# A change to a kernel

A Trainium2 kernel in raw Bass. Each change is traced through the code before it is run; then its result is given, and at the end why.

## The inputs

The reference program's inputs, by name, type and shape:

~~~text
x: float32 [16, 128, 256]
ctx_2048: float32 [16, 128, 256]
mask_Bx1xSxS_fk0: float32 [16, 1, 128, 128]
g_xattn: float32 [2]
g_ffn: float32 [2]
L0_xattn_theta_w: float32 [64, 128]
L0_xattn_theta_b: float32 [64]
L0_xattn_phi_w: float32 [64, 128]
L0_xattn_phi_b: float32 [64]
L0_xattn_g_w: float32 [64, 128]
L0_xattn_g_b: float32 [64]
L0_xattn_ln_gamma: float32 [64, 256]
L0_xattn_ln_beta: float32 [64, 256]
L0_xattn_out_w: float32 [128, 64]
L0_xattn_out_b: float32 [128]
L0_ffn_gate_w: float32 [64, 256]
L0_ffn_w_gate: float32 [64, 256, 176]
L0_ffn_w_up: float32 [64, 256, 176]
L0_ffn_w_down: float32 [64, 176, 256]
L0_ffn_sw_gate: float32 [256, 352]
L0_ffn_sw_up: float32 [256, 352]
L0_ffn_sw_down: float32 [352, 256]
L1_xattn_Wq: float32 [256, 256]
L1_xattn_Wk: float32 [256, 256]
L1_xattn_Wv: float32 [256, 256]
L1_xattn_Wo: float32 [256, 256]
L1_xattn_gate: float32 [1, 32, 1, 1]
L1_ffn_gate_weight: float32 [8, 256]
L1_ffn_w1: float32 [8, 256, 256]
L1_ffn_w2: float32 [8, 256, 256]
~~~

## The kernel

This version passes the check below. Parts that the changes do not touch are left out, as marked.

~~~python
import concourse.bass as bass
from concourse import mybir
from contextlib import ExitStack
import numpy as np
F32 = mybir.dt.float32
BF16 = mybir.dt.bfloat16
U32 = mybir.dt.uint32
I32 = mybir.dt.int32
ACT = mybir.ActivationFunctionType
ALU = mybir.AluOpType
AX = mybir.AxisListType
P = 128
B, S, H = 16, 128, 256
TOK = B * S
HC = H // P
# ... lines 16 to 23 left out
E2, CAP2 = 8, 320
SLOTS2 = E2 * CAP2
CH2 = [(0, 128), (128, 128), (256, 64)]
# ... lines 27 to 32 left out
class Count:
    def __init__(self):
        self.n = 0
    def one(self):
        self.n += 1
        return 1
    def restart(self):
        n, self.n = self.n, 0
        return n
# ... lines 42 to 47 left out
    for _ in range(3):
# ... lines 49 to 54 left out
def build(nc, x, ctx, ctxT, mask, gates, theta_w, theta_b, phi_w, phi_b, g_w, g_b, gamma, beta, out_w, out_b,
# ... lines 56 to 58 left out
    rows2 = nc.dram_tensor("rows2", [SLOTS2, H], F32, kind="Internal").ap()
    youts = nc.dram_tensor("youts", [SLOTS2 + 1, H], F32, kind="Internal").ap()
    with ExitStack() as whole:
        def sb(name, shape, dt=F32, where=whole):
            return where.enter_context(nc.sbuf_tensor(name, shape, dt))
        def sem(name):
            return whole.enter_context(nc.semaphore(name))
        pb = [whole.enter_context(nc.psum_tensor(f"bank{i}", [P, 512], F32)) for i in range(8)]
        X = sb("X", [P, B, H])
        idn = sb("idn", [P, P])
        upr = sb("upr", [P, P], BF16)
        ones_b = sb("ones_b", [P, P], BF16)
        tanh_g = sb("tanh_g", [P, 4])
# ... lines 72 to 78 left out
        slot_g = sb("slot_g", [P, B], U32)
        wt2 = sb("wt2", [P, B])
        dve_done, pool_done = sem("dve_done"), sem("pool_done")
# ... lines 82 to 89 left out
        with ExitStack() as ph:
# ... lines 91 to 126 left out
            before = sb("before", [P, W1 + 1, E1], BF16, where=ph)
# ... lines 128 to 138 left out
            with nc.Block() as block:
                @block.sync
                def _(sp):
# ... lines 142 to 177 left out
                def _(pool):
                    gp, did = nc.gpsimd, Count()
# ... lines 180 to 202 left out
                            pool.sem_inc(s["h_ready"], 1)
# ... lines 204 to 206 left out
                def _(act):
                    sc = nc.scalar
# ... lines 209 to 236 left out
                def _(dve):
# ... lines 238 to 255 left out
                    with dve.Fori(0, NIT) as it:
# ... lines 257 to 284 left out
                        for p in range(W1):
# ... lines 286 to 290 left out
                            v.scalar_tensor_tensor(st2[:, p, 1:2], st2[:, p, 0:1], st2[:, p, 0:1], st2[:, p, 1:2], ALU.mult, ALU.add).then_inc(dve_done, did.one())
                            dve.wait_ge(dve_done, did.n)
                            dve.sem_inc(s["st2_ready"], 1)
                        for p in range(W1):
# ... lines 295 to 299 left out
                            v.tensor_scalar(mvv[0:LAT, p:p + 1], mvv[0:LAT, p:p + 1], -1.0, EPS, ALU.mult, ALU.add).then_inc(dve_done, did.one())
# ... lines 301 to 306 left out
                        for p in range(W1):
                            dve.wait_ge(s["w_ready"], it * W1 + p + 1)
                            xb = X[:, bass.ds(it * W1 + p, 1), :]
                            v.scalar_tensor_tensor(xn[p][:, :], bank_b[p][:, 0:H], ob[:, 0:1], CX[:, bass.ds(it * W1 + p, 1), :].rearrange("p a h -> p (a h)"), ALU.add, ALU.add).then_inc(dve_done, did.one())
                            dve.wait_ge(dve_done, did.n)
                            v.scalar_tensor_tensor(xb.rearrange("p a h -> p (a h)"), xn[p][:, :], tanh_g[:, 0:1], xb.rearrange("p a h -> p (a h)"), ALU.mult, ALU.add).then_inc(dve_done, did.one())
# ... lines 313 to 322 left out
                        for p in range(W1):
                            dve.wait_ge(s["lg_ready"], it * W1 + p + 1)
                            v.tensor_reduce(nmax[:, p, 0:1], bank_b[p][:, 448:512], axis=AX.X, op=ALU.max, negate=True).then_inc(dve_done, did.one())
                            dve.wait_ge(dve_done, did.n)
                            dve.sem_inc(s["lnm_ready"], 1)
                        for p in range(W1):
# ... lines 329 to 342 left out
                            v.tensor_reduce(mf[:, :], eq[:, :, :].rearrange("p k e -> p e k"), axis=AX.X, op=ALU.add).then_inc(dve_done, did.one())
# ... lines 344 to 347 left out
                            v.tensor_tensor(before[:, p + 1, :], before[:, p, :], mb[:, p, :], ALU.add).then_inc(dve_done, did.one())
# ... lines 349 to 367 left out
                        for p in range(W1):
                            dve.wait_ge(s["ix_ready"], it * W1 + p + 1)
                            v.tensor_tensor(idx1f[:, :], idx1f[:, :], bank_b[p][:, 384:400], ALU.add).then_inc(dve_done, did.one())
# ... lines 371 to 373 left out
                        for p in range(W1):
                            dve.wait_ge(s["dn_ready"], it * W1 + p + 1)
                            xb = X[:, bass.ds(it * W1 + p, 1), :].rearrange("p a h -> p (a h)")
                            v.scalar_tensor_tensor(xb, bank_a[p][:, 0:H], tanh_g[:, 2:3], xb, ALU.mult, ALU.add).then_inc(dve_done, did.one())
# ... lines 378 to 380 left out
                        dve.sem_inc(dve_done, -did.restart())
# ... lines 382 to 384 left out
                    dve.sem_inc(dve_done, -did.restart())
                @block.tensor
                def _(pe):
# ... lines 388 to 390 left out
                    with pe.Fori(0, NIT) as it:
# ... lines 392 to 421 left out
                        for p in range(W1):
                            pe.wait_ge(s["h_ready"], it * W1 + p + 1)
                            t.matmul(bank_b[p][:, 0:H], ow[:, :], hh[p][:, :], start=True, stop=True).then_inc(s["w_ready"], 1)
                        for p in range(W1):
# ... lines 426 to 428 left out
                            last.then_inc(s["xt_ready"], 1)
# ... lines 430 to 459 left out
        with ExitStack() as ph:
# ... lines 461 to 469 left out
            slots_in = [sem(f"slots_in{q}") for q in range(2)]
            names = ["slots_free", "st_ready", "xsT_sb", "ug_ready", "silu_ready", "hm_ready", "ht_ready", "hT_sb", "y_ready", "y_taken"]
            s = {n: sem("e_" + n) for n in names}
            with nc.Block() as block:
                @block.sync
                def _(sp):
                    sp.dma_start(qrt[:, :], quarter).then_inc(consts_in, 16)
                    with sp.Fori(1, N2 // R2) as it:
                        for r in range(R2):
                            sp.wait_ge(experts_free, (it - 1) * R2 + r + 1)
                            sp.dma_start(wgu_sb[r][:, :, :, :], w_gu[:, bass.ds((it * R2 + r) * 4, 4), :, :]).then_inc(experts_in[r], 16)
                            sp.dma_start(wd_sb[r][:, :, :, :], w_d[:, bass.ds((it * R2 + r) * 4, 4), :, :]).then_inc(experts_in[r], 16)
                @block.gpsimd
                def _(pool):
                    gp, did = nc.gpsimd, Count()
                    for _ in range(2):
                        pool.sem_inc(s["slots_free"], 1)
                    with pool.Fori(0, N2 // R2) as it:
                        for r in range(R2):
                            q = r % 2
                            pool.wait_ge(s["slots_free"], it * R2 + r + 1)
                            gp.tensor_copy(idxc[q][:, :], idx1[:, bass.ds(it * R2 + r, 1)]).then_inc(pool_done, did.one())
                            pool.wait_ge(pool_done, did.n)
                            pool.indirect_dma_start(xs[q][:, :], None, rows1, bass.IndirectOffsetOnAxis(ap=idxc[q][:, :], axis=0),
                                                    bounds_check=TOK, oob_is_err=False).then_inc(slots_in[q], 16)
                        pool.wait_ge(pool_done, did.n)
                        pool.sem_inc(pool_done, -did.restart())
                @block.scalar
                def _(act):
                    sc = nc.scalar
                    with act.Fori(0, N2 // R2) as it:
                        for r in range(R2):
                            q, n = r % 2, it * R2 + r + 1
                            act.wait_ge(s["st_ready"], n)
                            sc.activation(xsT[q][:, :, :], pb[q][:, 0:H], ACT.Copy).then_inc(s["xsT_sb"], 1)
                            act.wait_ge(s["ug_ready"], n)
                            sc.activation(hm[q][:, :], pb[2 + q][:, 0:I1], ACT.Silu).then_inc(s["silu_ready"], 1)
                            act.wait_ge(s["ht_ready"], n)
                            sc.activation(hT[q][:, :, :], pb[4 + q][0:I1H, 0:2 * P], ACT.Copy).then_inc(s["hT_sb"], 1)
                @block.vector
                def _(dve):
                    v, did = nc.vector, Count()
                    dve.wait_ge(consts_in, 16 * 18)
                    with dve.Fori(0, N2 // R2) as it:
                        for r in range(R2):
                            q, n = r % 2, it * R2 + r + 1
                            dve.wait_ge(slots_in[q], it * 32 + (r // 2 + 1) * 16)
                            v.tensor_tensor(w4[:, q, :], xs[q][:, bass.ds(H + (it * R2 + r) * 4, 4)], qrt[:, :], ALU.mult).then_inc(dve_done, did.one())
                            dve.wait_ge(dve_done, did.n)
                            v.tensor_reduce(ws[:, q:q + 1], w4[:, q, :], axis=AX.X, op=ALU.add).then_inc(dve_done, did.one())
# ... lines 520 to 523 left out
                            v.tensor_tensor(hm[q][:, :], hm[q][:, :], pb[2 + q][:, I1:2 * I1], ALU.mult).then_inc(dve_done, did.one())
                            dve.wait_ge(dve_done, did.n)
                            dve.sem_inc(s["hm_ready"], 1)
                            dve.wait_ge(s["y_ready"], n)
                            v.tensor_scalar(yy[q][:, :], pb[6 + q][:, 0:H], ws[:, q:q + 1], None, ALU.mult).then_inc(dve_done, did.one())
                            dve.wait_ge(dve_done, did.n)
                            for k in range(3):
                                part = parts[:, bass.ds(it * R2 + r, 1), k, :].rearrange("p a h -> p (a h)")
# ... lines 532 to 538 left out
                        dve.sem_inc(dve_done, -did.restart())
                @block.tensor
                def _(pe):
                    t = nc.tensor
                    with pe.Fori(0, N2 // R2) as it:
                        for r in range(R2):
                            q, n = r % 2, it * R2 + r + 1
                            pe.wait_ge(slots_in[q], it * 32 + (r // 2 + 1) * 16)
                            for c in range(HC):
                                last = t.transpose(pb[q][:, c * P:(c + 1) * P], xs[q][:, c * P:(c + 1) * P], idn[:, :])
# ... lines 549 to 551 left out
                            for c in range(HC):
                                for e in range(4):
                                    last = t.matmul(pb[2 + q][32 * e:32 * e + 32, 0:2 * I1], xsT[q][:, c, 32 * e:32 * e + 32],
                                                    wgu_sb[r][:, e, c, :], start=c == 0, stop=c == HC - 1)
                            last.then_inc(s["ug_ready"], 1)
                            pe.wait_ge(s["hm_ready"], n)
                            for c in range(2):
                                last = t.transpose(pb[4 + q][0:I1H, c * P:(c + 1) * P], hm[q][:, c * I1H:(c + 1) * I1H], idn[:, :])
                            last.then_inc(s["ht_ready"], 1)
                            pe.wait_ge(s["hT_sb"], n)
                            for c in range(2):
                                for e in range(4):
                                    last = t.matmul(pb[6 + q][32 * e:32 * e + 32, 0:H], hT[q][:, c, 32 * e:32 * e + 32],
                                                    wd_sb[r][:, e, c, :], start=c == 0, stop=c == 1)
                            last.then_inc(s["y_ready"], 1)
# ... lines 567 to 572 stand in the diff
            g2w = sb("g2w", [P, HC, E2], where=ph)
            cosv, sinv = (sb(n, [P, HD], where=ph) for n in ("cosv", "sinv"))
            grp = sb("grp", [P, 4], where=ph)
            hg = sb("hg", [P, NH], where=ph)
            iota_t = sb("iota_t", [P, P], where=ph)
            onehot = sb("onehot", [P, N2, P], BF16, where=ph)
            cT = [sb(f"cT{p}", [P, HC, P], where=ph) for p in range(2)]
            mk = [sb(f"mk{p}", [P, P], where=ph) for p in range(2)]
            xn = sb("xc", [P, H], where=ph)
            xT = sb("xcT", [P, H + E2], where=ph)
            qk = sb("qk", [P, 2, NH, HD], where=ph)
# ... lines 584 to 605 left out
            i8 = sb("i8c", [P, 8], U32, where=ph)
            sm = sb("sm", [P, 16], where=ph)
            e8, m8, c8, pe8, n8 = (sb(n, [P, E2], where=ph) for n in ("e8", "m8", "c8", "pe8", "n8"))
            m8b = sb("m8b", [P, E2], BF16, where=ph)
            before2 = sb("before2", [P, E2], BF16, where=ph)
            sl = [sb(f"sl{p}", [P, 1], U32, where=ph) for p in range(2)]
# ... lines 612 to 618 left out
            s = {n: sem("c_" + n) for n in names}
            ctx_in = [sem(f"ctx_in{p}") for p in range(2)]
            xn4_out = [sem(f"xn4_out{p}") for p in range(2)]
            kd_in = [sem(f"kd_in{p}") for p in range(2)]
            score = pb[0:4]
            trp, otb, mb_ = pb[4], pb[5:7], pb[7]
# ... lines 625 to 630 left out
            with nc.Block() as block:
                @block.sync
                def _(sp):
# ... lines 634 to 637 left out
                    sp.dma_start(hg[:, :], hgate.rearrange("(a n) -> a n", a=1).to_broadcast([P, NH])).then_inc(consts_in, 16)
                    for p in range(2):
                        sp.sem_inc(s["cin_free"], 1)
                    def load(b, p):
                        sp.wait_ge(s["cin_free"], b + 1)
                        sp.dma_start(cT[p][:, :, :], ctxT[bass.ds(b, 1), :, :, :].rearrange("a p c t -> p (a c) t")).then_inc(ctx_in[p], 16)
                        sp.dma_start(mk[p][:, :], mask[bass.ds(b, 1), :, :].rearrange("a p k -> p (a k)")).then_inc(ctx_in[p], 16)
                    def spread_keys(b, p):
                        for a in (1, 0):
                            sp.wait_ge(s["kb_ready"], b * 2 + 2 - a)
                            for g in range(4):
# ... lines 649 to 654 stand in the diff
                        load(it * 2, 0)
                        spread_keys(it * 2 - 1, 1)
                        load(it * 2 + 1, 1)
                        spread_keys(it * 2, 0)
                    spread_keys(B - 1, 1)
                @block.gpsimd
                def _(pool):
                    gp, did = nc.gpsimd, Count()
                    gp.iota(iota_t[:, :], [[1, P]], base=0, channel_multiplier=0, allow_small_or_imprecise_dtypes=True).then_inc(pool_done, did.one())
                    for p in range(2):
                        for a in range(2):
                            gp.memset(vv[p][a][:, :, :], 0.0).then_inc(pool_done, did.one())
                    pool.wait_ge(pool_done, did.n)
                    for p in range(2):
                        for a in range(2):
                            gp.memset(vv[p][a][:, :, HD:HD + 1], 1.0).then_inc(pool_done, did.one())
# ... lines 671 to 674 left out
                    def which_slots():
                        for j in range(N2):
                            gp.tensor_scalar(onehot[:, j, :], iota_t[:, :], idx1f[:, j:j + 1], None, ALU.is_equal).then_inc(pool_done, did.one())
                        pool.wait_ge(pool_done, did.n)
                        gp.tensor_scalar(iota_t[:, :], iota_t[:, :], float(P), None, ALU.add).then_inc(pool_done, did.one())
                        pool.wait_ge(pool_done, did.n)
                        pool.sem_inc(s["one_ready"], 1)
                    def rope(b):
# ... lines 683 to 686 left out
                        gp.tensor_tensor(r4[:, :, 0:hf], q4[:, :, hf:HD], sinv[:, 0:hf].unsqueeze(1).to_broadcast([P, 2 * NH, hf]), ALU.mult).then_inc(pool_done, did.one())
                        gp.tensor_tensor(r4[:, :, hf:HD], q4[:, :, 0:hf], sinv[:, hf:HD].unsqueeze(1).to_broadcast([P, 2 * NH, hf]), ALU.mult).then_inc(pool_done, did.one())
                        pool.wait_ge(pool_done, did.n)
                        gp.tensor_tensor(q4, q4, cosv[:, :].unsqueeze(1).to_broadcast([P, 2 * NH, HD]), ALU.mult).then_inc(pool_done, did.one())
                        pool.wait_ge(pool_done, did.n)
                        gp.tensor_tensor(q4, q4, r4, ALU.add).then_inc(pool_done, did.one())
                        pool.wait_ge(pool_done, did.n)
                        pool.sem_inc(s["rope_ready"], 1)
                    def keys(b, a, spread):
# ... lines 696 to 702 left out
                        for c in range(HC):
                            gp.tensor_tensor(kb[a][:, c, :, :], kT[:, a, c, :].unsqueeze(1).to_broadcast([P, 4, P]),
# ... lines 705 to 707 left out
                    def scatter(b, p):
                        pool.wait_ge(s["sl_ready"], b + 1)
                        pool.sem_inc(pool_passed, 1)
                        pool.indirect_dma_start(rows2, bass.IndirectOffsetOnAxis(ap=sl[p][:, :], axis=0), xn4[p][:, :], None,
# ... lines 712 to 736 left out
                    pool.sem_inc(pool_done, -did.restart())
                    with pool.Fori(*LOOP) as b:
# ... lines 739 to 741 left out
                        pool.sem_inc(pool_done, -did.restart())
# ... lines 743 to 745 left out
                    pool.sem_inc(pool_done, -did.restart())
                @block.scalar
                def _(act):
                    sc = nc.scalar
                    act.wait_ge(consts_in, CONSTS3)
                    sc.activation(hg[:, :], hg[:, :], ACT.Tanh).then_inc(hgate_made, 1)
                    act.wait_ge(s["buffers_made"], 1)
                    def hook(k, b, p, has1, end1, end2):
                        if end2 and k == 2:
                            act.wait_ge(s["x4T_ready"], b - 1)
                            sc.activation(x4T[:, :, :], mb_[:, 0:H], ACT.Copy).then_inc(s["x4T_sb"], 1)
                        if end2 and k == 5:
                            act.wait_ge(s["ln_ready"], b - 1)
                            sc.activation(e8[:, :], c8[:, :], ACT.Exp, bias=sm[:, 0:1], accum_out=sm[:, 1:2]).then_inc(s["e8_ready"], 1)
# ... lines 760 to 764 left out
                        if has1 and k == 7:
                            act.wait_ge(s["qk_ready"], b + 2)
                            sc.activation(qk[:, :, :, :], mb_[:, :], ACT.Copy).then_inc(s["qk_sb"], 1)
                        if has1 and k == 8:
                            act.wait_ge(s["ka_ready"], b + 2)
                            sc.activation(ak[:, :], mb_[:, 0:H], ACT.Copy)
                            sc.activation(vv[1 - p][1][:, :, 0:HD], mb_[:, H:2 * H].rearrange("p (h d) -> p h d", d=HD), ACT.Copy).then_inc(s["ka_sb"], 1)
                        if has1 and k == 9:
                            act.wait_ge(s["v_ready"], b + 2)
                            sc.activation(vv[1 - p][0][:, :, 0:HD], mb_[:, 0:H].rearrange("p (h d) -> p h d", d=HD), ACT.Copy)
                            sc.activation(kT[:, 1, :, :], mb_[:, H:2 * H], ACT.Copy).then_inc(s["v_sb"], 1)
                        if has1 and k == 10:
                            act.wait_ge(s["qkT_ready"], b + 2)
                            sc.activation(qT[1 - p][:, :, :], mb_[:, 0:H], ACT.Copy, scale=float(HD) ** -0.5)
                            sc.activation(kT[:, 0, :, :], mb_[:, H:2 * H], ACT.Copy).then_inc(s["qkT_sb"], 1)
                        if end1 and k == 11:
                            act.wait_ge(s["aT_ready"], b)
                            sc.activation(atT[:, :, :], mb_[:, 0:H], ACT.Copy).then_inc(s["aT_sb"], 1)
                    def evacuate(b, w):
                        if w < NM:
                            act.wait_ge(s["tr_ready"], b * U + w + 1)
                            sc.activation(prT[w % 2][:, :, :], trp[:, :], ACT.Copy).then_inc(s["evac_main"], 1)
                    def outputs(b, w):
                        act.wait_ge(s["ot_ready"], b * 4 + w // 4 + 1)
                        sc.activation(ots[w // 4 % 2][:, :, :], otb[w // 4 % 2][:, :], ACT.Copy).then_inc(s["ot_sb"], 1)
# ... lines 790 to 820 left out
                def _(dve):
# ... lines 822 to 833 left out
                    def normalise(i, a, done, count, dst, src):
# ... lines 835 to 840 left out
                        if i == 2:
                            v.tensor_scalar(w, mv[:, a, 1:2], EPS, None, ALU.add).then_inc(done, count.one())
                        if i == 3:
                            v.tensor_scalar(t.bitcast(I32), w.bitcast(I32), 1, None, ALU.arith_shift_right).then_inc(done, count.one())
                        if i == 4:
                            v.tensor_scalar(y.bitcast(I32), t.bitcast(I32), -1.0, float(RSQRT_MAGIC), ALU.mult, ALU.add).then_inc(done, count.one())
# ... lines 847 to 850 left out
                        if i in (7, 10, 13):
                            v.scalar_tensor_tensor(y, half, 1.5, y, ALU.add, ALU.mult).then_inc(done, count.one())
                        if i == 14:
                            v.tensor_scalar(dst, src, mv[:, a, 0:1], y, ALU.subtract, ALU.mult).then_inc(done, count.one())
                    def combined(b, slot):
                        if slot == 4:
                            dve.wait_ge(s["comb_ready"], b + 1)
                            v.scalar_tensor_tensor(batch(b), mb_[:, 0:H], tanh_g[:, 2:3], batch(b), ALU.mult, ALU.add).then_inc(s["norm_done"], norm.one())
# ... lines 859 to 870 left out
                    def attended(b, slot):
# ... lines 872 to 881 left out
                        if slot == 25:
                            dve.wait_ge(s["att_done"], att.n)
                            v.tensor_tensor(at[:, :, :], at[:, :, :], at2[:, :, :], ALU.add).then_inc(s["att_done"], att.one())
                            dve.wait_ge(s["att_done"], att.n)
                            dve.sem_inc(s["at_ready"], 1)
                    def projected(b, slot):
                        if slot == 40:
                            dve.wait_ge(s["wo_ready"], b + 1)
                            v.scalar_tensor_tensor(batch(b), mb_[:, 0:H], tanh_g[:, 1:2], batch(b), ALU.mult, ALU.add).then_inc(s["end_done"], end.one())
# ... lines 891 to 894 left out
                    def routed(b, p, slot):
# ... lines 896 to 903 left out
                        if slot == 12:
                            dve.wait_ge(s["lg_ready"], b + 1)
                            v.tensor_copy(c8[:, :], mb_[:, 0:E2]).then_inc(s["end_done"], end.one())
# ... lines 907 to 916 left out
                        if slot == 16:
                            dve.wait_ge(s["end_done"], end.n)
                            v.tensor_scalar(m8[:, :], iota_e[:, 0:E2], sm[:, 2:3], None, ALU.is_equal).then_inc(s["end_done"], end.one())
# ... lines 920 to 928 left out
                        if slot == 21:
                            dve.wait_ge(s["xcT_sb"], b + 4)
                            v.tensor_tensor(n8[:, :], xT[:, H:H + E2], m8[:, :], ALU.mult).then_inc(s["end_done"], end.one())
                            v.tensor_tensor(before2[:, :], before2[:, :], m8b[:, :], ALU.add).then_inc(s["end_done"], end.one())
                        if slot == 23:
                            dve.wait_ge(s["end_done"], end.n)
                            v.tensor_reduce(sm[:, 4:5], pe8[:, :], axis=AX.X, op=ALU.add).then_inc(s["end_done"], end.one())
                            v.tensor_reduce(sm[:, 5:6], n8[:, :], axis=AX.X, op=ALU.add).then_inc(s["end_done"], end.one())
                        if slot == 24:
                            dve.wait_ge(s["end_done"], end.n)
                            v.tensor_scalar(sm[:, 6:7], sm[:, 5:6], float(CAP2), None, ALU.is_le).then_inc(s["end_done"], end.one())
                            v.scalar_tensor_tensor(sm[:, 8:9], sm[:, 2:3], float(CAP2), sm[:, 5:6], ALU.mult, ALU.add).then_inc(s["end_done"], end.one())
                        if slot == 26:
                            dve.wait_ge(s["end_done"], end.n)
                            v.tensor_tensor(wt2[:, bass.ds(b, 1)], sm[:, 4:5], sm[:, 6:7], ALU.mult).then_inc(s["end_done"], end.one())
                            v.tensor_scalar(sm[:, 7:8], sm[:, 6:7], -SKIP, SKIP - 1.0, ALU.mult, ALU.add).then_inc(s["end_done"], end.one())
                        if slot == 27:
                            dve.wait_ge(s["end_done"], end.n)
                            v.tensor_tensor(sm[:, 8:9], sm[:, 8:9], sm[:, 7:8], ALU.add).then_inc(s["end_done"], end.one())
                        if slot == 28:
                            dve.wait_ge(s["end_done"], end.n)
                            v.tensor_copy(sl[p][:, :], sm[:, 8:9]).then_inc(s["end_done"], end.one())
                            v.tensor_scalar(slot_g[:, bass.ds(b, 1)], sm[:, 8:9], float(SLOTS2), None, ALU.min).then_inc(s["end_done"], end.one())
# ... lines 952 to 967 left out
                    def outputs(b, w):
                        a, half = w // 8, w // 4 % 2
                        dve.wait_ge(s["ob_ready"], b * 4 + w // 4 + 1)
                        v.tensor_copy(oa[:, a, 16 * half:16 * half + 16, :], otb[w // 4 % 2][:, :].rearrange("p (h d) -> p h d", d=32)[:, :, 0:HD + 1]).then_inc(s["o_taken"], 1)
                    def turn(b, p, loads, has1, end1, end2, first=False):
                        dve.wait_ge(dve_done, did.n)
                        for u in range(U):
                            dve.wait_ge(s["sc_ready"], b * U + u + 1)
                            sp4 = score[u % 4][:, :].rearrange("p (h t) -> p h t", h=4)
                            if u < NM:
                                v.tensor_tensor(sp4, sp4, mk[p][:, :].unsqueeze(1).to_broadcast([P, 4, P]), ALU.add).then_inc(dve_done, did.one())
# ... lines 979 to 982 left out
                            v.tensor_reduce(nm[:, u % 4, :], sp4, axis=AX.X, op=ALU.max, negate=True).then_inc(s["nm_ready"], 1)
# ... lines 984 to 998 left out
                    def restart():
                        for done, count in ((dve_done, did), (s["norm_done"], norm), (s["end_done"], end), (s["att_done"], att)):
                            dve.wait_ge(done, count.n)
                            dve.sem_inc(done, -count.restart())
# ... lines 1003 to 1022 left out
                def _(pe):
# ... lines 1024 to 1107 left out
                    def transposes(b, w, first=False):
                        pe.wait_ge(s["p_ready"], b * U + w + 1)
                        if w == 0 and not first:
                            pe.wait_ge(s["evac_ad"], b * NM)
                        if 1 <= w <= NM:
                            pe.wait_ge(s["evac_main"], b * NM + w)
                        if w > NM:
                            pe.wait_ge(s["evac_ad"], b * NM + w - NM)
                        for h in range(4):
                            last = t.transpose(trp[:, h * P:(h + 1) * P], pr[w % 4][:, h, :], idn[:, :])
                        last.then_inc(s["tr_ready"], 1)
# ... lines 1119 to 1130 left out
                    def outputs(b, w):
                        pe.wait_ge(s["ot_sb"], b * 4 + w // 4 + 1)
                        for k in range(4):
                            last = t.transpose(otb[w // 4 % 2][:, k * P:(k + 1) * P], ots[w // 4 % 2][:, k, :], idn[:, :])
                        last.then_inc(s["ob_ready"], 1)
                    def turn(b, p, loads, spread, has1, has2, end1, end2, first=False):
                        pe.wait_ge(kd_in[p], spread)
                        for u in range(U):
# ... lines 1139 to 1151 left out
                            if u in (0, 4) and not first:
                                outputs(b - 1, 8 + u)
                            if u in (8, 12):
                                outputs(b, u - 8)
# ... lines 1156 to 1163 left out
                    with pe.Fori(*LOOP) as b:
                        turn(b, 0, b * 16 + 32, b * 64 + 128, True, True, True, True)
                        turn(b + 1, 1, b * 16 + 64, b * 64 + 128, True, True, True, True)
                    for b, has1, has2, end1, end2 in LASTS:
                        turn(b, b % 2, 32 * ((b + 1) // 2 + 1), 128 * (b // 2 + 1), has1, has2, end1, end2)
                    for w in (14, 15):
                        transposes(B - 1, w)
                        values(B - 1, 1, w - 1)
                    values(B - 1, 1, 15)
                    outputs(B - 1, 8)
                    outputs(B - 1, 12)
# ... lines 1175 to 1209 stand in the diff
                    for q in range(2):
                        act.sem_inc(y_out[q], 32)
                    with act.Fori(0, E2 // 2) as it:
                        for q in range(2):
# ... lines 1214 to 1242 stand in the diff
                        pool.wait_ge(pool_done, did.n)
                        pool.sem_inc(pool_done, -did.restart())
# ... lines 1245 to 1301 stand in the diff
    from concourse.bass_utils import run_bass_kernel_spmd
    import ml_dtypes
    g = {k: np.asarray(v) for k, v in a.items()}
    f = np.float32
    inv = 1.0 / 10000.0 ** (np.arange(0, HD, 2, dtype=f) / HD)
    emb = np.outer(np.arange(S, dtype=f), inv)
    emb = np.concatenate([emb, emb], -1)
    cosv, sinv = np.cos(emb).astype(f), np.sin(emb).astype(f)
    sinv[:, :HD // 2] *= -1
    rows = np.arange(P)
    wgu = np.concatenate([g["L0_ffn_w_gate"], g["L0_ffn_w_up"]], -1)
    ins = {
        "x": g["x"].transpose(1, 0, 2), "ctx": g["ctx_2048"].transpose(1, 0, 2),
        "ctxT": g["ctx_2048"].transpose(0, 2, 1).reshape(B, HC, P, S).transpose(0, 2, 1, 3),
# ... lines 1316 to 1330 left out
        "gate2_w": g["L1_ffn_gate_weight"].T.reshape(HC, P, E2).transpose(1, 0, 2),
        "w1": g["L1_ffn_w1"].reshape(E2, HC, P, H).transpose(2, 0, 1, 3),
        "w2": g["L1_ffn_w2"].reshape(E2, HC, P, H).transpose(2, 0, 1, 3),
        "ident": np.eye(P, dtype=f), "upper": np.triu(np.ones((P, P), f)).astype(ml_dtypes.bfloat16),
        "cos": cosv, "sin": sinv,
        "group": (rows[:, None] % 32 // 8 == np.arange(4)).astype(f),
        "quarter": (rows[:, None] // 32 == np.arange(4)).astype(f),
# ... lines 1338 to 1343 left out
    args.append(nc.dram_tensor("out_x", (P, B, H), _mb.dt.float32, kind="ExternalOutput").ap())
# ... lines 1345 to 1347 left out
~~~

## The check

Each version is built for the chip and then run in the instruction-level simulator with its race detector on. The run must end, and the outputs must be finite and agree with the reference within bounds. A version can fail by a data race, a semaphore race, a deadlock, NaN or inf, wrong values, a read of memory that it has not written, or a refusal by the build. The simulator fills memory that was never written with NaN and refuses most reads of bytes that still belong to an earlier tile.

## Change 1, to the kernel above

~~~diff
--- before.py
+++ after.py
@@ -567,6 +567,10 @@
                             pe.wait_ge(s["y_taken"], n)
                             pe.sem_inc(experts_free, 1)
         phase12.close()
+        phase34 = ExitStack()
+        w1s = [sb(f"w1s{q}", [P, HC, H], where=phase34) for q in range(2)]
+        w2s = [sb(f"w2s{q}", [P, HC, H], where=phase34) for q in range(2)]
+        w1_in, w2_in = [sem(f"w1_in{q}") for q in range(2)], [sem(f"w2_in{q}") for q in range(2)]
         with ExitStack() as ph:
             wq = sb("wq", [P, HC, 3 * H], where=ph)
             wo_sb = sb("wo_sb", [P, HC, H], where=ph)
@@ -649,6 +653,9 @@
                                 sp.dma_start(kd[p][a][32 * g:32 * g + 32, :, 4 * g:4 * g + 4, :], kb[a][32 * g:32 * g + 32, :, :, :]).then_inc(kd_in[p], 16)
                     load(0, 0)
                     load(1, 1)
+                    for q in range(2):
+                        sp.dma_start(w1s[q][:, :, :], w1[:, q, :, :]).then_inc(w1_in[q], 16)
+                        sp.dma_start(w2s[q][:, :, :], w2[:, q, :, :]).then_inc(w2_in[q], 16)
                     sp.wait_ge(s["kd_zero"], 4)
                     spread_keys(0, 0)
                     with sp.Fori(1, B // 2) as it:
@@ -1175,35 +1182,39 @@
                     for b, has1, has2, end1, end2 in ENDS:
                         for k in range(U):
                             hook(k, b, b % 2, 0, has1, has2, end1, end2)
+        NY = 8
         with ExitStack() as ph:
-            w1s = [sb(f"w1s{q}", [P, HC, H], where=ph) for q in range(2)]
-            w2s = [sb(f"w2s{q}", [P, HC, H], where=ph) for q in range(2)]
             xe = [sb(f"xe{q}", [P, 3, H], where=ph) for q in range(2)]
             xeT = [sb(f"xeT{q}", [P, HC, CAP2], where=ph) for q in range(2)]
             mid = [sb(f"mid{q}", [P, HC, CAP2], where=ph) for q in range(2)]
             ye = [sb(f"ye{q}", [P, 3, H], where=ph) for q in range(2)]
-            sgc = [sb(f"sgc{q}", [P, 1], U32, where=ph) for q in range(2)]
-            yg = [sb(f"yg{q}", [P, H], where=ph) for q in range(2)]
-            res = [sb(f"res{q}", [P, H], where=ph) for q in range(2)]
-            names = ["in_free", "xt_ready", "xt_sb", "h_ready", "h_sb", "y_ready", "y_sb", "yg_free", "res_ready"]
+            sgc = [sb(f"sgc{q}", [P, 1], U32, where=ph) for q in range(NY)]
+            yg = [sb(f"yg{q}", [P, H], where=ph) for q in range(NY)]
+            res = [sb(f"res{q}", [P, H], where=ph) for q in range(NY)]
+            wt2g = sb("wt2g", [P, B], where=ph)
+            names = ["xt_ready", "xt_sb", "h_ready", "h_sb", "y_ready", "y_sb", "yg_free", "res_ready"]
             s = {n: sem("d_" + n) for n in names}
-            e_in = [sem(f"e_in{q}") for q in range(2)]
+            rows_in = [sem(f"rows_in{q}") for q in range(2)]
             y_out = [sem(f"y_out{q}") for q in range(2)]
-            yg_in = [sem(f"yg_in{q}") for q in range(2)]
-            res_out = [sem(f"res_out{q}") for q in range(2)]
+            yg_in = [sem(f"yg_in{q}") for q in range(NY)]
+            res_out = sem("res_out")
             with nc.Block() as block:
                 @block.sync
                 def _(sp):
+                    def load_rows(e, q):
+                        sp.dma_start(xe[q][:, 0:2, :], rows2[bass.ds(e * CAP2, 2 * P), :].rearrange("(c p) n -> p c n", p=P)).then_inc(rows_in[q], 16)
+                        sp.dma_start(xe[q][0:64, 2, :], rows2[bass.ds(e * CAP2 + 2 * P, 64), :]).then_inc(rows_in[q], 16)
                     for q in range(2):
-                        sp.sem_inc(s["in_free"], 1)
-                    with sp.Fori(0, E2 // 2) as it:
+                        load_rows(q, q)
+                    with sp.Fori(0, E2 // 2 - 1) as it:
                         for q in range(2):
-                            e = it * 2 + q
-                            sp.wait_ge(s["in_free"], e + 1)
-                            sp.dma_start(w1s[q][:, :, :], w1[:, bass.ds(e, 1), :, :].rearrange("p a c n -> p (a c) n")).then_inc(e_in[q], 16)
-                            sp.dma_start(w2s[q][:, :, :], w2[:, bass.ds(e, 1), :, :].rearrange("p a c n -> p (a c) n")).then_inc(e_in[q], 16)
-                            sp.dma_start(xe[q][:, 0:2, :], rows2[bass.ds(e * CAP2, 2 * P), :].rearrange("(c p) n -> p c n", p=P)).then_inc(e_in[q], 16)
-                            sp.dma_start(xe[q][0:64, 2, :], rows2[bass.ds(e * CAP2 + 2 * P, 64), :]).then_inc(e_in[q], 16)
+                            e = it * 2 + q + 2
+                            sp.wait_ge(s["xt_ready"], it * 2 + q + 1)
+                            load_rows(e, q)
+                            sp.wait_ge(s["h_ready"], it * 2 + q + 1)
+                            sp.dma_start(w1s[q][:, :, :], w1[:, bass.ds(e, 1), :, :].rearrange("p a c n -> p (a c) n")).then_inc(w1_in[q], 16)
+                            sp.wait_ge(s["y_ready"], it * 2 + q + 1)
+                            sp.dma_start(w2s[q][:, :, :], w2[:, bass.ds(e, 1), :, :].rearrange("p a c n -> p (a c) n")).then_inc(w2_in[q], 16)
                 @block.scalar
                 def _(act):
                     sc = nc.scalar
@@ -1214,29 +1225,25 @@
                             n = it * 2 + q + 1
                             act.wait_ge(s["h_ready"], n)
                             for m in range(HC):
-                                last = sc.activation(mid[q][:, m, :], pb[2 + m][:, 0:CAP2], ACT.Gelu)
+                                last = sc.activation(mid[q][:, m, :], pb[2 + 2 * q + m][:, 0:CAP2], ACT.Gelu)
                             last.then_inc(s["h_sb"], 1)
-                            act.wait_ge(s["y_sb"], n)
+                            act.wait_ge(s["y_sb"], n + 1)
                             act.dma_start(youts[bass.ds((it * 2 + q) * CAP2, 2 * P), :].rearrange("(c p) n -> p c n", p=P), ye[q][:, 0:2, :]).then_inc(y_out[q], 16)
                             act.dma_start(youts[bass.ds((it * 2 + q) * CAP2 + 2 * P, 64), :], ye[q][0:64, 2, :]).then_inc(y_out[q], 16)
-                    for q in range(2):
-                        act.sem_inc(res_out[q], 16)
-                    with act.Fori(0, B // 2) as it:
-                        for q in range(2):
-                            act.wait_ge(s["res_ready"], it * 2 + q + 1)
-                            act.dma_start(out[:, bass.ds(it * 2 + q, 1), :].rearrange("p a h -> p (a h)"), res[q][:, :]).then_inc(res_out[q], 16)
-                    for q in range(2):
-                        act.wait_ge(res_out[q], 16 * (B // 2 + 1))
+                    with act.Fori(0, B // NY) as it:
+                        for q in range(NY):
+                            act.wait_ge(s["res_ready"], it * NY + q + 1)
+                            act.dma_start(out[:, bass.ds(it * NY + q, 1), :].rearrange("p a h -> p (a h)"), res[q][:, :]).then_inc(res_out, 16)
+                    act.wait_ge(res_out, 16 * B)
                 @block.gpsimd
                 def _(pool):
                     gp, did = nc.gpsimd, Count()
                     for q in range(2):
-                        pool.sem_inc(s["yg_free"], 1)
                         pool.wait_ge(y_out[q], 32 * (E2 // 2 + 1))
-                    with pool.Fori(0, B // 2) as it:
-                        for q in range(2):
-                            pool.wait_ge(s["yg_free"], it * 2 + q + 1)
-                            gp.tensor_copy(sgc[q][:, :], slot_g[:, bass.ds(it * 2 + q, 1)]).then_inc(pool_done, did.one())
+                    with pool.Fori(0, B // NY) as it:
+                        for q in range(NY):
+                            pool.wait_ge(s["yg_free"], it * NY + q + 1)
+                            gp.tensor_copy(sgc[q][:, :], slot_g[:, bass.ds(it * NY + q, 1)]).then_inc(pool_done, did.one())
                             pool.wait_ge(pool_done, did.n)
                             pool.indirect_dma_start(yg[q][:, :], None, youts, bass.IndirectOffsetOnAxis(ap=sgc[q][:, :], axis=0),
                                                     bounds_check=SLOTS2, oob_is_err=False).then_inc(yg_in[q], 16)
@@ -1245,57 +1252,75 @@
                 @block.vector
                 def _(dve):
                     v, did = nc.vector, Count()
-                    with dve.Fori(0, E2 // 2) as it:
+                    dve.sem_inc(s["y_sb"], 1)
+                    for _ in range(NY):
+                        dve.sem_inc(s["yg_free"], 1)
+                    v.tensor_scalar(wt2g[:, :], wt2[:, :], tanh_g[:, 3:4], None, ALU.mult).then_inc(dve_done, did.one())
+                    def transposed(n, q):
+                        dve.wait_ge(s["xt_ready"], n)
+                        for c in range(HC):
+                            last = v.tensor_copy(xeT[q][:, c, :], pb[c][:, 0:CAP2])
+                        last.then_inc(s["xt_sb"], 1)
+                    def outputs(n, q, stored):
+                        dve.wait_ge(s["y_ready"], n)
+                        dve.wait_ge(y_out[q], stored)
+                        v.tensor_copy(ye[q][:, 0:2, :], pb[6][:, :])
+                        v.tensor_copy(ye[q][0:64, 2, :], pb[7][0:64, 0:H]).then_inc(s["y_sb"], 1)
+                    for q in range(2):
+                        transposed(q + 1, q)
+                    with dve.Fori(0, E2 // 2 - 1) as it:
                         for q in range(2):
-                            n = it * 2 + q + 1
-                            dve.wait_ge(s["xt_ready"], n)
-                            for c in range(HC):
-                                v.tensor_copy(xeT[q][:, c, :], pb[c][:, 0:CAP2]).then_inc(dve_done, did.one())
-                            dve.wait_ge(dve_done, did.n)
-                            dve.sem_inc(s["xt_sb"], 1)
-                            dve.wait_ge(s["y_ready"], n)
-                            dve.wait_ge(y_out[q], it * 32 + 32)
-                            v.tensor_copy(ye[q][:, 0:2, :], pb[4][:, :]).then_inc(dve_done, did.one())
-                            v.tensor_copy(ye[q][0:64, 2, :], pb[5][0:64, 0:H]).then_inc(dve_done, did.one())
-                            dve.wait_ge(dve_done, did.n)
-                            dve.sem_inc(s["y_sb"], 1)
-                        dve.wait_ge(dve_done, did.n)
-                        dve.sem_inc(dve_done, -did.restart())
-                    with dve.Fori(0, B // 2) as it:
-                        for q in range(2):
+                            transposed(it * 2 + q + 3, q)
+                            outputs(it * 2 + q + 1, q, it * 32 + 32)
+                    for q in range(2):
+                        outputs(E2 - 1 + q, q, 16 * E2)
+                    dve.wait_ge(dve_done, did.n)
+                    dve.sem_inc(dve_done, -did.restart())
+                    with dve.Fori(0, B // NY) as it:
+                        for q in range(NY):
                             dve.wait_ge(yg_in[q], it * 16 + 16)
-                            v.tensor_scalar(yg[q][:, :], yg[q][:, :], wt2[:, bass.ds(it * 2 + q, 1)], tanh_g[:, 3:4], ALU.mult, ALU.mult).then_inc(dve_done, did.one())
-                            dve.wait_ge(dve_done, did.n)
-                            dve.wait_ge(res_out[q], it * 16 + 16)
-                            v.tensor_tensor(res[q][:, :], yg[q][:, :], X[:, bass.ds(it * 2 + q, 1), :].rearrange("p a h -> p (a h)"), ALU.add).then_inc(dve_done, did.one())
-                            dve.wait_ge(dve_done, did.n)
-                            dve.sem_inc(s["res_ready"], 1)
+                            xb = X[:, bass.ds(it * NY + q, 1), :].rearrange("p a h -> p (a h)")
+                            v.scalar_tensor_tensor(res[q][:, :], yg[q][:, :], wt2g[:, bass.ds(it * NY + q, 1)], xb, ALU.mult, ALU.add).then_inc(s["res_ready"], 1)
+                            dve.wait_ge(s["res_ready"], it * NY + q + 1)
                             dve.sem_inc(s["yg_free"], 1)
-                        dve.wait_ge(dve_done, did.n)
-                        dve.sem_inc(dve_done, -did.restart())
                 @block.tensor
                 def _(pe):
                     t = nc.tensor
-                    with pe.Fori(0, E2 // 2) as it:
+                    def transposes(q, rows):
+                        pe.wait_ge(rows_in[q], rows)
+                        for c in range(HC):
+                            for o, m in CH2:
+                                last = t.transpose(pb[c][:, o:o + m], xe[q][0:m, o // P, c * P:(c + 1) * P], idn[0:m, 0:m])
+                        last.then_inc(s["xt_ready"], 1)
+                    def hidden(n, q, weights):
+                        pe.wait_ge(w1_in[q], weights)
+                        pe.wait_ge(s["xt_sb"], n)
+                        for m in range(HC):
+                            for c in range(HC):
+                                last = t.matmul(pb[2 + 2 * q + m][:, 0:CAP2], w1s[q][:, c, m * P:(m + 1) * P], xeT[q][:, c, :], start=c == 0, stop=c == HC - 1)
+                        last.then_inc(s["h_ready"], 1)
+                    def outputs(n, q, weights):
+                        pe.wait_ge(w2_in[q], weights)
+                        pe.wait_ge(s["y_sb"], n)
+                        pe.wait_ge(s["h_sb"], n)
+                        for j, (o, m) in enumerate(CH2):
+                            for c in range(HC):
+                                last = t.matmul(pb[6 + j // 2][0:m, (j % 2) * H:(j % 2) * H + H], mid[q][:, c, o:o + m], w2s[q][:, c, :], start=c == 0, stop=c == HC - 1)
+                        last.then_inc(s["y_ready"], 1)
+                    transposes(0, 32)
+                    pe.wait_ge(s["xt_sb"], 1)
+                    transposes(1, 32)
+                    hidden(1, 0, 16)
+                    with pe.Fori(0, E2 // 2 - 1) as it:
                         for q in range(2):
-                            n = it * 2 + q + 1
-                            pe.wait_ge(e_in[q], it * 64 + 64)
-                            for c in range(HC):
-                                for o, m in CH2:
-                                    last = t.transpose(pb[c][:, o:o + m], xe[q][0:m, o // P, c * P:(c + 1) * P], idn[0:m, 0:m])
-                            last.then_inc(s["xt_ready"], 1)
-                            pe.wait_ge(s["xt_sb"], n)
-                            for m in range(HC):
-                                for c in range(HC):
-                                    last = t.matmul(pb[2 + m][:, 0:CAP2], w1s[q][:, c, m * P:(m + 1) * P], xeT[q][:, c, :], start=c == 0, stop=c == HC - 1)
-                            last.then_inc(s["h_ready"], 1)
-                            pe.wait_ge(s["h_sb"], n)
-                            for j, (o, m) in enumerate(CH2):
-                                for c in range(HC):
-                                    last = t.matmul(pb[4 + j // 2][0:m, (j % 2) * H:(j % 2) * H + H], mid[q][:, c, o:o + m], w2s[q][:, c, :], start=c == 0, stop=c == HC - 1)
-                            last.then_inc(s["y_ready"], 1)
-                            pe.wait_ge(s["y_sb"], n)
-                            pe.sem_inc(s["in_free"], 1)
+                            pe.wait_ge(s["xt_sb"], it * 2 + q + 2)
+                            transposes(q, it * 32 + 64)
+                            hidden(it * 2 + q + 2, 1 - q, it * 16 + 16 + 16 * q)
+                            outputs(it * 2 + q + 1, q, it * 16 + 16)
+                    hidden(E2, 1, 8 * E2)
+                    for q in range(2):
+                        outputs(E2 - 1 + q, q, 8 * E2)
+        phase34.close()
 def kernel(**a):
     import concourse.bacc as bacc
     from concourse import mybir as _mb
~~~

### Trace

1. Hunks in order.
 - New stack `phase34` holds w1s and w2s (two [P, 2, 256] fp32 each, 8 KiB per partition in all), plus semaphores w1_in and w2_in.
 - Phase 3 SP gains four loads of w1/w2 for experts 0 and 1.
 - `NY = 8`: sgc, yg, res and yg_in become eight deep. wt2g is new, e_in gives way to rows_in, in_free goes, and res_out becomes one semaphore.
 - SP: rows, w1 and w2 are reloaded on xt_ready, h_ready and y_ready.
 - ACT: hidden banks are `pb[2 + 2 * q + m]`, it waits y_sb at n + 1, and the output stores increment a single res_out.
 - Pool: the gather loop runs B // NY trips of eight.
 - DVE: helpers `transposed` and `outputs`, and a fused final operation.
 - PE: software pipeline, with y in pb[6] and pb[7].

2. Who writes w1s and w2s before PE first reads them? Phase 3 SP issues `w1[:, q, :, :]` into `w1s[q]`, [P, 2, 256] on both sides, with w1_in[q] += 16; w2 is the same. PE opens with `hidden(1, 0, 16)`, which waits w1_in[0] >= 16. The buffers live in `phase34`, outlive phase 3's `ph`, and close after phase 4. Growth in phase 3 is 8 KiB and the total cannot be formed from the printed lines.

3. Weight and row counts. SP runs it = 0..2, with e = 2..7. rows_in[q] is 32 after the preamble, then 64, 96, 128. PE asks `it * 32 + 64`: 64, 96, 128. w1_in[0] is 16, 32, 48, 64, and PE asks 16, then for n = 3, 5, 7 it asks 32, 48, 64. w1_in[1] is asked 16, 32, 48 inside the loop and 64 by `hidden(E2, 1, 8 * E2)`. w2_in is asked 16, 32, 48 and then 64. All counts agree. The Trainium skill on DMA (semaphore increments by 16) warns that partial completions of two DMAs can mix in one count. Each next load into a slot here follows a PE product that already waited for the full count, so successive loads of a slot cannot mix; the two row DMAs of one load do share a count, and PE waits for their total.

4. Can SP overwrite an operand that PE still reads? `load_rows(e, q)` follows xt_ready >= n, w1s follows h_ready >= n, and w2s follows y_ready >= n, each incremented by the last matmul that reads the buffer. The Trainium skill's TensorE page states that matmuls complete in program order, so the last increment covers the earlier ones. Closed.

5. PE trip it = 0, q = 0: xt_sb >= 2, transposes into pb[0:2] give xt_ready 3, `hidden(2, 1, 16)` into pb[4:6] gives h_ready 2, `outputs(1, 0, 16)` into pb[6:8] needs y_sb >= 1 (DVE's initial increment) and h_sb >= 1, and gives y_ready 1.
 q = 1: xt_sb >= 3, xt_ready 4, `hidden(3, 0, 32)` reuses pb[2:4]. Has ACT finished with pb[2:4]? `outputs(1)` already waited h_sb >= 1. Middle trip it = 1, q = 0: hidden(4) reuses pb[4:6] after outputs(2) waited h_sb >= 2. Last: transposes n = 8, hidden(7), outputs(6), then hidden(8), outputs(7), outputs(8). No bank is written while another engine reads it.

6. xeT and mid reuse. DVE writes xeT[0] for n = 3 after xt_ready >= 3, issued on PE after hidden(1). For n = 4, hidden(2) precedes transposes(4). ACT writes mid[0] for n = 3 after h_ready >= 3, and outputs(1) precedes hidden(3) on PE. Both are ordered.

7. Does the cycle SP, PE, DVE, ACT stall? PE needs rows e = 2 before y_ready 1. SP loads them on xt_ready 1, before its own wait for y_ready 1. DVE runs transposed(3) before outputs(1), and PE produces xt_ready 3 before y_ready 1. ACT stops at y_sb >= 2 for n = 1, which DVE supplies after y_ready 1, needing only h_sb 1. PE's outputs(2) needs h_sb 2, which ACT reaches after that store is issued. At the end DVE has run transposed(8) before outputs(7) and outputs(8), and PE matches. No deadlock.

8. ye and y_out. The initial 32, then 32 per store pair: DVE asks 32, 64, 96 and at the tail `16 * E2` = 128, that is 32 + 3 * 32. Pool asks 160 = 32 + 4 * 32. ACT's wait y_sb >= n + 1 allows for the initial one. Both copies feed ye[q], with only the second incrementing. The Trainium skill's TensorE page calls ACT and DVE strict FIFO, so this looks adequate, though less explicit than the removed waits.

9. wt2g: [P, 16] is written once with dve_done 1, and `dve.wait_ge(dve_done, did.n)` with did.n = 1 stands before the final loop. It is then lowered by 1. The per-partition column operand in `scalar_tensor_tensor` is [P, 1] in SBUF, and yg and xb are both SBUF tensors starting at partition 0. Legal and ordered.

10. yg reuse. DVE increments yg_free eight times, and Pool asks `it * NY + q + 1`: 1..8 in trip 0, 9..16 in trip 1. The ninth arrives only after `dve.wait_ge(s["res_ready"], 1)`, so yg[0] and sgc[0] have been consumed. yg_in[q] reaches 16 and then 32, as asked.

11. res reuse. B // NY = 16 // 8 = 2 trips, so res[0] is written for batch 0 and again for batch 8. ACT's store of batch 0 is `act.dma_start(out[...], res[q][:, :]).then_inc(res_out, 16)`. Does anything hold DVE's second write until that store has read res[0]? The removed line `dve.wait_ge(res_out[q], it * 16 + 16)` did so. In the new loop DVE waits yg_in[0] >= 32, then writes res[0], and its next wait is on its own res_ready.

12. Could yg_in carry the order indirectly? yg_in[0] = 32 comes from Pool's second gather, released by yg_free >= 9, which DVE raises after its own first operation. Neither Pool nor DVE waits on res_out in this loop. ACT's only wait on res_out is `act.wait_ge(res_out, 16 * B)` = 256, after all stores. So DVE's write of batch 8 and the DMA read of batch 0 from res[0] have no path between them. The same holds for all eight q. Whether the bytes really go wrong depends on store time against gather time, but the order is absent on every schedule.

13. The single res_out has only one wait, at the full total 256, so it is not ambiguous.

14. Weighing: the pipeline, banks, weight counts and y_out arithmetic close. The unordered reuse of res[q] on trip 1 remains, a write against a DMA read that a race detector should report. Wrong values would be only a timing-dependent consequence, and phase 3 space stays a small unknown. The forecast is a data race.

Verdict before the run: it fails with a data race (chance of passing: 6 in 100).

### Result

The version failed with a data race.

~~~text
RaceCondition: Single-core race (core 0)
WRITE(res0) without proper synchronization with prior op READ(res0) that updates res_out to 16, but this WRITE only waited on res_out >= 0. The prior op is SDMA packets on HWDGE queue of Activation (qActDynamicHW) engines 0,1,2,3,4,5,6,7,8,9,10,11,12,13,14,15 (#16 on engine 0).
Prior Instruction I-6909 : ACT DMACopy out=[dt.float32@out_x_set:R[Activation_tmp_6907][[4096, 128], [1, 256]], R64[Activation_bcreg1_lo:Activation_bcreg1_hi]] in=[dt.float32@res0_set:[[256, 128], [1, 256]], R64[Activation_bcreg1_lo:Activation_bcreg1_hi]] queue=qActDynamicHW mode=Copy oob_is_err=True cce_op=AluOpType.bypass single_packet=False ant_dge_precooked=True  update:S[res_out]+=16
Current Instruction I-7153 : DVE TensorScalarPtr out=[dt.float32@res0_set:[[256, 128], [1, 256]]] in=[dt.float32@yg0_set:[[256, 128], [1, 256]], dt.float32@wt2g_set:R[DVE_tmp_7158][[16, 128], [1, 1]], dt.float32@X_set:R[DVE_tmp_7164][[4096, 128], [1, 256]]] op0=AluOpType.mult reverse0=False op1=AluOpType.add reverse1=False apply_transpose=False is_tensor_scalar_addr=False is_scalar_tensor_tensor=True is_tensor_tensor_scan=False negate_second_output=False  update:S[d_res_ready]++1
~~~

## Trying a fix

Steps 11 and 12 found it: the current WRITE(res0) is DVE's trip-1 result, the prior READ is ACT's store of batch 0, raising `res_out` to 16. DVE must wait for all eight trip-0 stores, 16 * 8 = 128, which keeps the single semaphore.

~~~diff
--- before.py
+++ after.py
@@ -1278,4 +1278,5 @@
                     dve.sem_inc(dve_done, -did.restart())
                     with dve.Fori(0, B // NY) as it:
+                        dve.wait_ge(res_out, it * 16 * NY)
                         for q in range(NY):
                             dve.wait_ge(yg_in[q], it * 16 + 16)
~~~

The wait asks 0 on trip 0 and 128 on trip 1. Before it passes only eight stores can be issued, because the ninth needs `res_ready` 9, so 128 means that every trip-0 read has finished. ACT issues those eight without needing anything from trip 1, so no cycle forms. The final wait for 256 is unchanged. The remaining risk is a fault later in trip 1 or wrong values, which the stopped run could not show. Chance of passing: 92 in 100.

The patched version passed the check.

The run confirms the wait in the simulator; the patched version was not run on a chip. It gives up an overlap: DVE's write of batch 8 also waits for the stores of batches 1 to 7. Eight semaphores, with a wait for `it * 16` inside the `q` loop, would order each slot alone; that was not run.

## Why change 1 failed

The deciding rule is the DMA rule that step 3 cites from the skill: a transfer's own semaphore shows that it has finished only when its full increment has arrived, and a shared semaphore shows it when every transfer that can feed the count is in it. Before the change the per-slot `dve.wait_ge(res_out[q], it * 16 + 16)` protected each write; the change removed it and left DVE no wait on `res_out`. A chip could store batch 8's values in batch 0's place if the store lagged behind the gather; how often was not measured.

The trace in hindsight. The forecast was right. Step 11 decided it by asking what holds the second write behind its store, and step 12 by ruling out an indirect path through `yg_free` and `yg_in`. Step 13 holds for the final wait on the total. Step 1 reads as if `phase34` held `w1_in` and `w2_in`, but `sem` enters every semaphore in `whole`. Step 2 is wrong that PE opens with `hidden(1, 0, 16)`: it opens with `transposes(0, 32)`, and that `hidden` call is its first read of `w1s`. Neither slip touches the fault. Step 2 left the space total open because allocations are left out; the version reached the simulator, so the build accepted it. Step 8's "looks adequate", on one increment covering two copies, rests on queue order. The patched version keeps those lines and passes, which settles them for the simulator only.

To carry over. When a per-slot DMA semaphore becomes one total waited on at the end, check that every later write to a reused source buffer still waits, directly or through a chain of waits, for the earlier store. Divide the number of items (here the `B` = 16 batches) by the new depth: a slot is reused if the result is more than one.
